# Start-up of the fused attention and MoE kernel: constant setup split across engines, with weight loads and semaphore thresholds rearranged

A Trainium2 kernel in raw Bass, reviewed for correctness before it was run.

## The reference

~~~python
import numpy as np
import jax
import jax.numpy as jnp
def _softmax(x, axis=-1):
    return jax.nn.softmax(x, axis=axis)
def _gelu(x):
    return jax.nn.gelu(x, approximate=True)
def _silu(x):
    return jax.nn.silu(x)
def _sigmoid(x):
    return jax.nn.sigmoid(x)
def _layernorm(x, axis=-1, eps=1e-05):
    m = jnp.mean(x, axis=axis, keepdims=True)
    v = jnp.var(x, axis=axis, keepdims=True)
    return (x - m) / jnp.sqrt(v + eps)
def _scatter_add(tgt, idx, src, axis=0):
    return tgt.at[idx].add(src)
def _segment_sum(src, seg, n):
    return jax.ops.segment_sum(src, seg, n)
kernel_name = 'mk_seq_preln_d1_jaxref_r8_dd3721'
def setup_inputs(seed: int=0):
    np.random.seed(seed)
    _w = jnp.asarray
    def _L0_attn_setup():
        import jax, jax.numpy as jnp
        import numpy as np
        B, L, D_IN, D_OUT, H, WIN = (1, 256, 128, 128, 16, 64)
        D_H = D_OUT // H
        key = jax.random.key(seed)
        ks = jax.random.split(key, 5)
        s = 0.02
        return {'x': jax.random.normal(ks[0], (B, L, D_IN), dtype=jnp.float32), 'Wq': jax.random.normal(ks[1], (D_IN, D_OUT), dtype=jnp.float32) * s, 'Wk': jax.random.normal(ks[2], (D_IN, D_OUT), dtype=jnp.float32) * s, 'Wv': jax.random.normal(ks[3], (D_IN, D_OUT), dtype=jnp.float32) * s, 'Wo': jax.random.normal(ks[4], (D_OUT, D_IN), dtype=jnp.float32) * s}
    _L0_attn_in = _L0_attn_setup()
    def _L0_ffn_setup():
        import jax, jax.numpy as jnp
        import numpy as np
        TOP_K = 2
        CAPACITY_FACTOR = 1.0
        key = jax.random.key(seed)
        ks = jax.random.split(key, 4)
        sl, bs, hs, ffn, E = (256, 8, 128, 512, 8)
        x = jax.random.normal(ks[0], (sl, bs, hs), dtype=jnp.float32)
        w_router = jax.random.normal(ks[1], (hs, E), dtype=jnp.float32) * 0.02
        w1 = jax.random.normal(ks[2], (E, hs, ffn), dtype=jnp.float32) * 0.02
        w2 = jax.random.normal(ks[3], (E, ffn, hs), dtype=jnp.float32) * 0.02
        bias = jnp.zeros((1, 1, hs), dtype=jnp.float32)
        return {'x': x, 'w_router': w_router, 'w1': w1, 'w2': w2, 'bias': bias}
    _L0_ffn_in = _L0_ffn_setup()
    _d = {'L0_attn_x': _L0_attn_in['x'], 'L0_attn_Wq': _L0_attn_in['Wq'], 'L0_attn_Wk': _L0_attn_in['Wk'], 'L0_attn_Wv': _L0_attn_in['Wv'], 'L0_attn_Wo': _L0_attn_in['Wo'], 'L0_ffn_w_router': _L0_ffn_in['w_router'], 'L0_ffn_w1': _L0_ffn_in['w1'], 'L0_ffn_w2': _L0_ffn_in['w2'], 'L0_ffn_bias': _L0_ffn_in['bias']}
    _x0 = _d['L0_attn_x']
    _d['L0_attn_x'] = jax.random.normal(jax.random.fold_in(jax.random.key(seed), 1), (8, 1024, 128), dtype=_x0.dtype)
    del _x0
    return _d
def reference(L0_attn_x, L0_attn_Wq, L0_attn_Wk, L0_attn_Wv, L0_attn_Wo, L0_ffn_w_router, L0_ffn_w1, L0_ffn_w2, L0_ffn_bias):
    def _L0_attn_ref(x, Wq, Wk, Wv, Wo):
        import jax, jax.numpy as jnp
        import numpy as np
        B, L, D_IN, D_OUT, H, WIN = (1, 256, 128, 128, 16, 64)
        D_H = D_OUT // H
        Bx, Lx, _ = x.shape
        W = min(WIN, Lx)
        scale = D_H ** (-0.5)
        def split_heads(t):
            return t.reshape(Bx, Lx, H, D_H).transpose(0, 2, 1, 3)
        q = split_heads(x @ Wq)
        k = split_heads(x @ Wk)
        v = split_heads(x @ Wv)
        offsets = jnp.arange(W) - (W - 1)
        idx = jnp.arange(Lx)[:, None] + offsets[None, :]
        invalid = idx < 0
        idx = jnp.clip(idx, 0, Lx - 1)
        k_win = jnp.take(k, idx, axis=2)
        v_win = jnp.take(v, idx, axis=2)
        scores = jnp.einsum('bhld,bhlwd->bhlw', q, k_win) * scale
        scores = jnp.where(invalid[None, None, :, :], -jnp.inf, scores)
        attn = jax.nn.softmax(scores, axis=-1)
        ctx = jnp.einsum('bhlw,bhlwd->bhld', attn, v_win)
        ctx = ctx.transpose(0, 2, 1, 3).reshape(Bx, Lx, D_OUT)
        return ctx @ Wo
    def _L0_ffn_ref(x, w_router, w1, w2, bias):
        import jax, jax.numpy as jnp
        import numpy as np
        TOP_K = 2
        CAPACITY_FACTOR = 1.0
        sl, bs, hs = x.shape
        E = w_router.shape[1]
        xf = x.reshape(-1, hs)
        T = xf.shape[0]
        capacity = int(CAPACITY_FACTOR * TOP_K * T / E)
        scores = jax.nn.softmax(xf @ w_router, axis=-1)
        expert_weights, top_experts = jax.lax.top_k(scores, TOP_K)
        flat_e = top_experts.reshape(-1)
        flat_w = expert_weights.reshape(-1)
        N = flat_e.shape[0]
        order = jnp.argsort(flat_e, stable=True)
        bin_ids = flat_e[order]
        tpe = jnp.zeros((E,), jnp.int32).at[flat_e].add(1)
        starts = jnp.cumsum(tpe) - tpe
        offsets = jnp.arange(N) - starts[bin_ids]
        valid = offsets < capacity
        slot = jnp.where(valid, bin_ids * capacity + offsets, E * capacity)
        src = order // TOP_K
        xb = jnp.zeros((E * capacity + 1, hs), x.dtype).at[slot].set(xf[src])
        xb = xb[:-1].reshape(E, capacity, hs)
        h = jax.nn.gelu(jnp.einsum('ech,ehf->ecf', xb, w1))
        y = jnp.einsum('ecf,efh->ech', h, w2).reshape(E * capacity, hs)
        yv = jnp.where(valid[:, None], y[jnp.minimum(slot, E * capacity - 1)], 0.0)
        out = jnp.zeros((T, hs), x.dtype).at[src].add(flat_w[order][:, None] * yv)
        return out.reshape(sl, bs, hs) + bias
    x = L0_attn_x
    x = x + _L0_attn_ref(_layernorm(x, axis=-1), L0_attn_Wq, L0_attn_Wk, L0_attn_Wv, L0_attn_Wo)
    x = x + _L0_ffn_ref(_layernorm(x, axis=-1), L0_ffn_w_router, L0_ffn_w1, L0_ffn_w2, L0_ffn_bias)
    return x
_drawn_inputs = setup_inputs
def setup_inputs(seed=0):
    import zlib
    import numpy as np
    out = dict(_drawn_inputs(seed))
    spreads = {'L0_ffn_bias': (0.0, 0.1)}
    factors = {'L0_attn_Wq': 8.0,
     'L0_attn_Wk': 8.0,
     'L0_attn_Wv': 8.0,
     'L0_attn_Wo': 7.971,
     'L0_ffn_w_router': 5.303,
     'L0_ffn_w1': 4.756,
     'L0_ffn_w2': 4.689}
    for name, (base, spread) in spreads.items():
        noise = np.random.default_rng([zlib.crc32(name.encode()), seed]).standard_normal(out[name].shape)
        drawn = base * np.exp(spread * noise) if base else spread * noise
        out[name] = jnp.asarray(drawn.astype(out[name].dtype))
    for name, factor in factors.items():
        out[name] = (out[name] * factor).astype(out[name].dtype)
    return out
~~~

## The kernel before

This version passed the check below.

Parts that the change does not touch are left out, as marked.

~~~python
import concourse.bass as bass
from concourse import mybir
from contextlib import ExitStack
F32 = mybir.dt.float32
F32R = mybir.dt.float32r
BF16 = mybir.dt.bfloat16
I32 = mybir.dt.int32
U32 = mybir.dt.uint32
ALU = mybir.AluOpType
ACT = mybir.ActivationFunctionType
AX = mybir.AxisListType
BATCH, SEQ, D = 8, 1024, 128
H, DH, WIN = 16, 8, 64
E, TOPK, F = 8, 2, 512
T = BATCH * SEQ
CAP = TOPK * T // E
P = 128
NTILE = T // P
NPAIR = NTILE // 2
PAIRS_PER_SEQ = SEQ // (2 * P)
GROUP = SEQ // P
NGROUP = NTILE // GROUP
BLK = WIN
UNITS = 8
HP = H // 2
QUADS = 4
HQ = H // QUADS
VW = 2 * DH + 2
ROW = D + E + 1
SPP = CAP // P
LEAD = 3
FRONT = 4
NEG = -1.0e30
EPS = 1e-5
MAGIC = float(0x5F3759DF)
LOWEST = -104.0
FC = F // P
ROUTED_AT = PAIRS_PER_SEQ - 2
START = 2
CHUNKS = SPP // 4
ADDED = 16 * 4 * CHUNKS // 2
def moe_block_kernel(nc, x, wq, wk, wv, wo, w_router, w1, w2, bias, out):
    ctx = ExitStack()
    with ctx:
        def sb(name, shape, dt=F32):
            return ctx.enter_context(nc.sbuf_tensor(name, shape, dt))
        def sem(name):
            return ctx.enter_context(nc.semaphore(name))
        slots_dram = nc.dram_tensor("slots_dram", (E * CAP, ROW), F32, kind="Internal").ap()
        rows_sb = sb("rows_sb", [P, FRONT + NTILE, ROW])
        logits_sb = sb("logits_sb", [P, FRONT + NTILE, E])
        wq_sb = sb("wq_sb", [P, D])
        wk_sb = sb("wk_sb", [P, D])
        wv_sb = sb("wv_sb", [P, D])
        wo_sb = sb("wo_sb", [HP * DH, 2, D])
        wr_sb = sb("wr_sb", [P, E])
        bias_sb = sb("bias_sb", [P, D])
        ident = sb("ident", [P, P])
        headmask = sb("headmask", [P, H])
        quadmask = sb("quadmask", [P, 2, HQ])
        window = sb("window", [BLK, 3, P])
        before = sb("before", [P, P], BF16)
        ones = sb("ones", [P, P], BF16)
        erank = sb("erank", [P, E])
        eslot = sb("eslot", [P, E])
# ... lines 66 to 76 left out
        qT = sb("qT", [P, 2, 2, 2 * P])
        kT = sb("kT", [P, QUADS, 4 * PAIRS_PER_SEQ + 1, P])
        v_sb = sb("v_sb", [P, 2, 4, HP, VW])
        qbd = [[sb(f"qbd{s}{half}", [P, 2, HQ, BLK]) for half in range(2)] for s in range(2)]
        negmax = sb("negmax", [P, 4, 4])
        probs = sb("probs", [P, 4, 4, P])
        probsT = sb("probsT", [P, 2, 4, P])
        rden = sb("rden", [P, 2, 2 * HP])
        ctx_sb = sb("ctx_sb", [P, 2, 3 * HP, DH])
        ctxT = sb("ctxT", [HP * DH, 2, 2, 2, BLK])
        xbias = sb("xbias", [P, 2, 2, D])
        r_m = sb("r_m", [P, GROUP])
# ... lines 89 to 91 left out
        r_oh = sb("r_oh", [P, 2, GROUP, E])
        r_sel = sb("r_sel", [P, GROUP + 1, E], BF16)
        r_pos = sb("r_pos", [P, GROUP, E])
        r_cnt = sb("r_cnt", [P, E])
        send_rows = sb("send_rows", [P, GROUP, ROW])
        slot_id = sb("slot_id", [P, 2, GROUP], I32)
        w1_sb = sb("w1_sb", [P, 2, F])
        w2_sb = sb("w2_sb", [P, 2, FC, D])
        with nc.sbuf_tensor("empty_rows", [P, SPP, ROW], F32) as empty_rows:
# ... lines 101 to 105 left out
        with nc.sbuf_tensor("x_sb", [P, FRONT + NTILE + 2 * 3, D], F32) as x_sb:
            pass
        hT = sb("hT", [P, 2, FC, 4 * P])
        bank = [ctx.enter_context(nc.psum_tensor(f"bank{i}", [P, 512], F32)) for i in range(8)]
        scores = bank[0:4]
        pt_ps = bank[4]
        o_ps = bank[5:7]
        misc = bank[7]
        last_rows = rows_sb[:, FRONT + NTILE - GROUP:, :]
        last_normed = rows_sb[:, FRONT + NTILE - 2:, 0:D]
        COUNTS = 256
        CTX_T, ATT = 0, 256
        def ctx_view(s):
            return o_ps[s][:, 0:2 * HP * VW].rearrange("p (j c) -> p j c", c=VW)
        ld_w = sem("ld_w")
        ld_x = [sem(f"ld_x{i}") for i in range(2)]
        c_pool = sem("c_pool")
        ld_mask = sem("ld_mask")
        c_dve = sem("c_dve")
        dve_chain = sem("dve_chain")
        d_init = sem("d_init")
        s_xn = sem("s_xn")
        s_xn2 = sem("s_xn2")
        s_xnT = sem("s_xnT")
        s_xnT_sb = sem("s_xnT_sb")
        s_qk = sem("s_qk")
        s_q_sb = sem("s_q_sb")
# ... lines 133 to 188 left out
        def keys_out(copy, m, quads):
            for g in quads:
                q = slice(32 * g, 32 * g + 32)
                blocks = misc[q, 2 * P:4 * P].rearrange("p (t b j) -> p t b j", t=2, b=2)
                for odd in range(2):
                    windows = kT[q, g, bass.ds(m % PAIRS_PER_SEQ * 4 + odd, 4), odd * BLK:odd * BLK + BLK]
                    last = copy(windows.rearrange("p (t w) j -> p t w j", t=2),
                                blocks[:, :, odd, :].unsqueeze(2).to_broadcast([32, 2, 2, BLK]))
            return last
        @block.sync
        def _(sp):
            xr = x.rearrange("b (s p) d -> p (b s) d", p=P)
            sp.dma_start(x_sb[:, FRONT:FRONT + 16, :], xr[:, 0:16, :]).then_inc(ld_x[0], 16)
            for src, dst in ((wq, wq_sb), (wk, wk_sb), (wv, wv_sb), (w_router, wr_sb)):
                sp.dma_start(dst[:, :], src).then_inc(ld_w, 16)
            wo4 = wo.rearrange("(j two d) n -> two j d n", two=2, d=DH)
            for two in range(2):
                for j in range(HP):
                    sp.dma_start(wo_sb[j * DH:(j + 1) * DH, two, :], wo4[two, j]).then_inc(ld_w, 16)
            sp.dma_start(bias_sb[:, :], bias.rearrange("a b d -> (a b) d").to_broadcast([P, D])).then_inc(ld_w, 16)
            sp.dma_start(x_sb[:, FRONT + 16:FRONT + NTILE, :], xr[:, 16:NTILE, :]).then_inc(ld_x[1], 16)
            sp.wait_ge(c_pool, 20)
            for e in range(E):
                sp.dma_start(slots_dram[e * CAP:(e + 1) * CAP, :].rearrange("(p j) w -> p (j w)", p=P),
                             empty_rows[:, :, :].rearrange("p j w -> p (j w)")).then_inc(d_init, 16)
            sp.dma_start(out[T:T + CAP, :].rearrange("(p j) w -> p j w", p=P),
                         empty_rows[:, :, 0:D]).then_inc(d_init, 16)
            out_tiles = out[0:T, :].rearrange("(t p) d -> p t d", p=P)
            def keep_rows(n):
                sp.wait_ge(s_xn2, n + 1)
                sp.dma_start(rows_sb[:, bass.ds(2 * n, 2), 0:D], xn2[:, :, :]).then_inc(s_rows, 16)
            def stage(g, n):
                sp.wait_ge(s_rows, START + 16 * (n + 1))
                sp.sem_inc(s_turn_sp, 1)
                sp.wait_ge(s_slot, g + 1)
                sp.dma_start(send_rows[:, :, :],
                             rows_sb[:, bass.ds(FRONT + g * GROUP, GROUP), :]).then_inc(s_send, 16)
            def put_out(n):
                sp.wait_ge(s_xbias, n + 1)
                sp.dma_start(out_tiles[:, bass.ds(2 * n, 2), :],
                             xbias[:, bass.ds(n % 2, 1)].rearrange("p o s d -> p (o s) d")).then_inc(s_out, 16)
            def pair(n, g=None):
# ... lines 231 to 234 left out
            keep_rows(0)
            walk(sp, pair)
            put_out(NPAIR - 1)
            keep_rows(NPAIR)
# ... lines 239 to 241 left out
            def load_weights(e, r):
                sp.dma_start(w1_sb[:, r:r + 1, :], w1_e[:, bass.ds(e, 1), :]).then_inc(ld_e[r], 16)
                sp.dma_start(w2_sb[:, r:r + 1, :, :], w2_e[:, bass.ds(e, 1)]).then_inc(ld_e[r], 16)
            def load_slots(e, r):
                for c in range(CHUNKS):
                    sp.dma_start(xg[:, r:r + 1, 4 * c:4 * c + 4, :].rearrange("p o j w -> p o (j w)"),
                                 slots_e[:, bass.ds(e, 1), 4 * c * ROW:4 * (c + 1) * ROW]).then_inc(ld_g[r][c], 16)
            load_weights(0, 0)
            load_weights(1, 1)
            sp.wait_ge(s_out, START + 16 * NPAIR)
            sp.wait_ge(d_init, 16 * (E + 1))
            sp.wait_ge(s_scat, 16 * TOPK * NTILE)
            load_slots(0, 0)
            load_slots(1, 1)
            with sp.Fori(1, E // 2) as ee:
                for r in range(2):
                    sp.wait_ge(f_y, CHUNKS * (2 * ee - 1 + r))
                    sp.sem_inc(s_turn_sp, 1)
                    load_weights(2 * ee + r, r)
                    for i in range(2):
                        sp.wait_ge(f_add[i], ADDED * (2 * ee - 1 + r))
                        sp.sem_inc(s_turn_sp, 1)
                    load_slots(2 * ee + r, r)
        @block.gpsimd
        def _(pool):
            pool.memset(ident[:, :], 0.0).then_inc(c_pool, 1)
            pool.memset(headmask[:, :], 1.0).then_inc(c_pool, 1)
            pool.memset(window[:, :, :], 0.0).then_inc(c_pool, 1)
            pool.memset(before[:, :], 1.0).then_inc(c_pool, 1)
            pool.wait_ge(c_pool, 4)
            pool.affine_select(out=ident[:, :], in_=ident[:, :], compare_op=ALU.not_equal, fill=1.0, base=0,
                               pattern=[[-1, P]], channel_multiplier=1).then_inc(c_pool, 1)
            pool.affine_select(out=headmask[:, :], in_=headmask[:, :], compare_op=ALU.is_ge, fill=0.0, base=0,
                               pattern=[[-DH, H]], channel_multiplier=1).then_inc(c_pool, 1)
            pool.affine_select(out=before[:, :], in_=before[:, :], compare_op=ALU.is_gt, fill=0.0, base=0,
                               pattern=[[1, P]], channel_multiplier=-1).then_inc(c_pool, 1)
            pool.wait_ge(c_pool, 7)
            pool.affine_select(out=headmask[:, :], in_=headmask[:, :], compare_op=ALU.is_ge, fill=0.0,
                               base=DH - 1, pattern=[[DH, H]], channel_multiplier=-1).then_inc(c_pool, 1)
            for w, blk in enumerate((0, 1, 0)):
                own, other = slice(blk * BLK, blk * BLK + BLK), slice((1 - blk) * BLK, (1 - blk) * BLK + BLK)
                pool.affine_select(out=window[:, w, own], in_=window[:, w, own], compare_op=ALU.is_ge,
                                   fill=NEG, base=0, pattern=[[-1, BLK]], channel_multiplier=1).then_inc(c_pool, 1)
                pool.affine_select(out=window[:, w, other], in_=window[:, w, other], compare_op=ALU.is_gt,
                                   fill=NEG, base=0, pattern=[[1, BLK]], channel_multiplier=-1).then_inc(c_pool, 1)
            pool.wait_ge(c_pool, 14)
            pool.memset(window[:, 2, BLK:], NEG).then_inc(c_pool, 1)
            def late_constants():
                pool.memset(empty_rows[:, :, :], 0.0).then_inc(c_pool, 1)
                pool.iota(rows_sb[:, FRONT:FRONT + NTILE, ROW - 1].bitcast(I32), pattern=[[P, NTILE]], base=0,
                          channel_multiplier=1).then_inc(c_pool, 1)
                pool.iota(erank[:, :], pattern=[[-1, E]], base=E, channel_multiplier=0,
                          allow_small_or_imprecise_dtypes=True).then_inc(c_pool, 1)
                pool.iota(eslot[:, :], pattern=[[CAP, E]], base=0, channel_multiplier=0,
                          allow_small_or_imprecise_dtypes=True).then_inc(c_pool, 1)
                pool.wait_ge(c_pool, 19)
                pool.iota(empty_rows[:, :, ROW - 1].bitcast(I32), pattern=[[1, SPP]], base=T,
                          channel_multiplier=SPP).then_inc(c_pool, 1)
            def spread_queries(m, s):
                for half in range(2):
                    q = qT[:, half, bass.ds(m % 2, 1), s * P:(s + 1) * P].rearrange("p o (b q) -> p (o b) q", b=2)
                    heads = quadmask[:, half, :].unsqueeze(1).unsqueeze(3)
                    last = pool.tensor_tensor(out=qbd[s][half][:, :, :, :],
                                              in0=q.unsqueeze(2).to_broadcast([P, 2, HQ, BLK]),
                                              in1=heads.to_broadcast([P, 2, HQ, BLK]), op=ALU.mult)
                last.then_inc(s_qbd, 1)
            def send(rows, tiles):
                for j in tiles:
# ... lines 310 to 320 left out
                    pool.wait_ge(s_send, 16 * g + 16)
                    pool.sem_inc(s_turn_pool, 1)
                    send(send_rows, range(GROUP // 2))
                pool.wait_ge(s_scores, UNITS * n + 8)
                spread_queries(n + 1, 1)
            def leave(n):
                pool.wait_ge(s_x2, START + 2 * n + 2)
                pool.wait_ge(s_out, START + 16 * n)
                pool.tensor_tensor(out=xbias[:, bass.ds(n % 2, 1)].rearrange("p o s d -> p (o s) d"),
                                   in0=x_sb[:, bass.ds(2 * n + FRONT, 2), :],
                                   in1=bias_sb[:, :].unsqueeze(1).to_broadcast([P, 2, D]),
                                   op=ALU.add).then_inc(s_xbias, 1)
            pool.wait_ge(c_dve, 2)
            pool.wait_ge(s_q_sb, 1)
            spread_queries(0, 0)
            spread_queries(0, 1)
            late_constants()
            pool.wait_ge(ld_w, 16 * 21)
            pair(0)
            with pool.Fori(1, PAIRS_PER_SEQ) as n:
                pair(n)
                leave(n - 1)
            pool.wait_ge(d_init, 16 * (E + 1))
            with pool.Fori(1, BATCH) as b:
                for i in range(PAIRS_PER_SEQ):
                    n = b * PAIRS_PER_SEQ + i
                    pair(n, b - 1 if i == ROUTED_AT + 1 else None)
                    leave(n - 1)
                send(send_rows, range(GROUP // 2, GROUP))
                pool.wait_ge(s_scat, 16 * TOPK * GROUP * b)
# ... lines 351 to 367 left out
                            compute_op=ALU.add).then_inc(f_add[c % 2], 16)
                pool.wait_ge(f_add[0], ADDED * (2 * ee + r + 1))
                pool.sem_inc(s_turn_pool, 1)
                pool.wait_ge(f_add[1], ADDED * (2 * ee + r + 1))
                pool.sem_inc(f_added, 1)
            pool.wait_ge(s_out, START + 16 * NPAIR)
            with pool.Fori(0, E // 2) as ee:
                for r in range(2):
                    add_results(ee, r)
        @block.scalar
        def _(act):
            act.wait_ge(c_pool, 15)
            act.wait_ge(c_dve, 1)
            for g in range(QUADS):
                other = slice(BLK, P) if g < QUADS // 2 else slice(0, BLK)
                of_pairs = kT[other, g, 0:4 * PAIRS_PER_SEQ, :].rearrange("p (i b) j -> p i b j", b=2)
                for blk in range(2):
                    act.dma_start(of_pairs[:, 1 - blk:, blk, :],
                                  window[:, blk:blk + 1, :].to_broadcast([BLK, 2 * PAIRS_PER_SEQ - (1 - blk), P])
                                  ).then_inc(ld_mask, 16)
                act.dma_start(kT[other, g, 0, :], window[:, 2, :]).then_inc(ld_mask, 16)
            def query_key(m):
                act.wait_ge(s_qk, m + 1)
                for half in range(2):
                    f = slice(half * P // 2, (half + 1) * P // 2)
                    last = nc.scalar.activation(qT[f, half, bass.ds(m % 2, 1), :].rearrange("p o q -> p (o q)"),
                                                misc[f, 0:2 * P], ACT.Copy, scale=float(DH) ** -0.5)
                last.then_inc(s_q_sb, 1)
                keys_out(nc.scalar.copy, m, range(QUADS // 2)).then_inc(s_k01_sb, 1)
            def values(m):
                act.wait_ge(s_v, m + 1)
                low, high = slice(0, BLK), slice(BLK, P)
                def put(half, ring, windows, t):
                    v = v_sb[half, bass.ds(ring, 1), windows, :, 0:2 * DH].rearrange("p o w j c -> p (o w) j c")
                    tile = misc[half, t * P:(t + 1) * P].rearrange("p (j c) -> p j c", j=HP).unsqueeze(1)
                    return nc.scalar.activation(v, tile.to_broadcast([BLK, windows.stop - windows.start, HP, 2 * DH]),
                                                ACT.Copy)
                put(low, m % 2, slice(0, 2), 0)
# ... lines 406 to 409 left out
            def exps(n, k):
                act.wait_ge(s_max, UNITS * n + k + 1)
                for c in range(4):
                    last = nc.scalar.activation(probs[:, k % 4, c, :], scores[k % 4][:, c * P:(c + 1) * P], ACT.Exp,
                                                bias=negmax[:, k % 4, c:c + 1])
                last.then_inc(s_exp, 1)
            def context_T(n, s):
                act.wait_ge(s_ctxT, 2 * n + s + 1)
                nc.scalar.activation(ctxT[:, s, :, :, :],
                                     o_ps[s][0:HP * DH, CTX_T:CTX_T + 2 * P].rearrange(
                                         "p (b h q) -> p h b q", b=2, h=2), ACT.Copy).then_inc(s_ctxT_sb, 1)
            def router_T(n):
                act.wait_ge(s_xn2T, START + n + 1)
                nc.scalar.activation(xn2T[:, :], misc[:, 0:2 * P], ACT.Copy).then_inc(s_xn2T_sb, 1)
            def gate_exps(g):
                act.wait_ge(s_shift, g + 1)
                nc.scalar.activation(r_ex[:, :, :], r_sh[:, :, :], ACT.Exp).then_inc(s_rexp, 1)
            def pair(n, g=None, first=False):
# ... lines 428 to 432 left out
                    if k == 1 and not first:
                        context_T(n - 1, 1)
                    if k == 1:
                        query_key(n + 1)
                    if k == 3:
                        values(n + 1)
                    if k == 3 and g is not None:
                        gate_exps(g)
                    if k == 5:
                        router_T(n)
                    if k == 6:
                        context_T(n, 0)
            act.wait_ge(c_dve, 2)
            query_key(0)
            values(0)
            for k in range(LEAD):
                exps(0, k)
            pair(0, first=True)
            walk(act, pair)
            context_T(NPAIR - 1, 1)
            router_T(NPAIR)
            router_T(NPAIR + 1)
            gate_exps(NGROUP - 1)
            def slots_hi(q, c):
                act.wait_ge(f_xT, q + 1)
                nc.scalar.activation(xT_hl[:, c % 2, 0, :], pt_ps[:, :], ACT.Copy).then_inc(f_xT_hi, 1)
            def experts(ee, last=False):
                for c in range(2 * CHUNKS):
                    q = ee * 2 * CHUNKS + c
                    for f in range(FC):
                        act.wait_ge(f_h, q * FC + f + 1)
                        nc.scalar.activation(hT[:, c % 2, f, :], bank[f][:, :], ACT.Gelu_apprx_tanh).then_inc(f_gelu, 1)
                    if not (last and c == 2 * CHUNKS - 1):
                        slots_hi(q + 1, c + 1)
            slots_hi(0, 0)
            with act.Fori(0, E // 2 - 1) as ee:
                experts(ee)
            experts(E // 2 - 1, last=True)
        @block.vector
        def _(dve):
# ... lines 473 to 480 left out
            def norms(chain, first, second, steps, normed=xn2):
                tiles = [x_sb[:, bass.ds(2 * a + FRONT + s, 1), :].rearrange("p o d -> p (o d)")
                         for a in (first, second) if a is not None for s in range(2)]
                w = len(tiles)
                v, y, a = veps[:, 0:w], rs_y[:, 0:w], rs_a[:, 0:w]
                mean, diff = meanvar[:, 0:w, 0], meanvar[:, 0:w, 1]
                for step in steps:
# ... lines 488 to 518 left out
                    else:
                        i = 0
                        for which, dst, done in ((first, xn, s_xn), (second, normed, s_xn2)):
                            if which is None:
                                continue
                            for s in range(2):
                                last = nc.vector.tensor_scalar(dst[:, s, :], tiles[i], meanvar[:, i, 0:1],
                                                               rs_y[:, i:i + 1], ALU.subtract, ALU.mult)
                                i += 1
                            last.then_inc(done, 1)
            ALL = range(16)
            def prep_T(m):
                dve.wait_ge(s_xnT, m + 1)
                nc.vector.tensor_copy(xnT[:, :], misc[:, 0:2 * P]).then_inc(s_xnT_sb, 1)
            def keys(m):
                dve.wait_ge(s_q_sb, m + 1)
                keys_out(nc.vector.tensor_copy, m, range(QUADS // 2, QUADS)).then_inc(s_k23_sb, 1)
            def score_max(n, k):
                dve.wait_ge(s_scores, UNITS * n + k + 1)
# ... lines 538 to 583 left out
            def shift(chain, g, part):
                lg = logits_sb[:, bass.ds(FRONT + g * GROUP, GROUP), :]
                if part == 0:
                    chain.mark(nc.vector.tensor_reduce(r_m[:, :], lg, AX.X, ALU.max))
# ... lines 588 to 596 left out
            def gates(chain, g, part):
                if part == 0:
                    chain.wait()
                    nc.vector.tensor_tensor(out=r_sel[:, 0:GROUP, :], in0=r_oh[:, 0, :, :], in1=r_oh[:, 1, :, :],
                                            op=ALU.add).then_inc(s_sel, 1)
                    dve.wait_ge(s_rexp, g + 1)
# ... lines 603 to 606 left out
                else:
                    chain.wait()
                    nc.vector.tensor_tensor(out=rows_sb[:, bass.ds(FRONT + g * GROUP, GROUP), D:D + E], in0=r_ex[:, :, :],
                                            in1=r_m[:, :].unsqueeze(2).to_broadcast([P, GROUP, E]), op=ALU.mult)
            def positions(chain, g, part):
                if part == 0:
                    dve.wait_ge(s_pos, g + 1)
                    pos = misc[:, COUNTS:COUNTS + (GROUP + 1) * E].rearrange("p (t e) -> p t e", e=E)
                    chain.mark(nc.vector.tensor_tensor(out=r_pos[:, :, :], in0=pos[:, 0:GROUP, :],
                                                       in1=r_cnt[:, :].unsqueeze(1).to_broadcast([P, GROUP, E]),
                                                       op=ALU.add))
                    chain.wait()
                    chain.mark(nc.vector.tensor_tensor(out=r_cnt[:, :], in0=pos[:, GROUP, :], in1=r_cnt[:, :],
                                                       op=ALU.add))
                    return
# ... lines 622 to 647 left out
                elif at == 2:
                    for part in ("others", "largest", "equal"):
                        pick(chain, 1, part)
                elif at == 3:
                    for part in ("ranks", "first", "mark"):
                        pick(chain, 1, part)
                elif at == 4:
                    for part in range(3):
                        gates(chain, g, part)
                elif at == 7:
                    for part in range(6):
                        positions(chain, g, part)
            nc.vector.memset(x_sb[:, 0:FRONT, :], 0.0)
            nc.vector.memset(x_sb[:, FRONT + NTILE:, :], 0.0)
            nc.vector.memset(kT[:, :, :, :], 0.0)
            nc.vector.memset(ones[:, :], 1.0)
            nc.vector.memset(ctx_sb[:, :, 2 * HP:, :], 0.0)
            nc.vector.memset(v_sb[:, :, :, :, 2 * DH:], 1.0)
            nc.vector.memset(v_sb[BLK:, 0, 0, :, 0:2 * DH], 0.0)
            nc.vector.memset(r_sel[:, GROUP, :], 0.0)
            nc.vector.memset(r_cnt[:, :], 0.0).then_inc(c_dve, 1)
            for i, free in enumerate((s_x2, s_xn2T, s_lg_sb, s_pt_sb, s_rows, s_out, s_sent, f_added)):
                nc.vector.memset(scratch[:, i:i + 1], 0.0).then_inc(free, START)
            nc.vector.memset(scratch[:, 15:16], 0.0).then_inc(f_y_sb, 2)
            dve.wait_ge(c_dve, 1)
            chain = Chain(0)
            dve.wait_ge(ld_x[0], 16)
            norms(chain, 0, None, ALL)
            dve.wait_ge(c_pool, 8)
            for half in range(2):
                f, other = (slice(h * BLK, (h + 1) * BLK) for h in (half, 1 - half))
                nc.vector.tensor_reduce(quadmask[f, half, :], headmask[f, :].rearrange("p (g h) -> p h g", g=QUADS),
                                        AX.X, ALU.add)
                nc.vector.memset(quadmask[other, half, :], 1.0)
                one_hot = ident[other, other].unsqueeze(1).to_broadcast([BLK, 8, BLK])
                last = nc.vector.tensor_copy(qT[other, half, :, :].rearrange("p r (b q) -> p (r b) q", q=BLK), one_hot)
            last.then_inc(c_dve, 1)
            prep_T(0)
            keys(0)
            dve.wait_ge(s_xnT, 1)
            norms(chain, 1, None, ALL)
            for k in range(LEAD):
                score_max(0, k)
            norms(chain, 2, -2, range(8))
            PRE = chain.steps
            PRE -= 1
            PER, ROUTE_STEPS = 15 + 2, 2 + 10 + 2 + 6
            def norm_step(chain, n, slot):
                if slot >= 8:
                    norms(chain, n + 3, n - 1, (slot - 8,))
                else:
                    norms(chain, n + 2, n - 2, (slot + 8,))
            def pair(n, g=None, first=False):
                chain = Chain(n * PER + PRE + ROUTE_STEPS * pair.routed + (1 if first else 0))
                for k in range(UNITS):
                    probs_T(n, k)
                    if k == 1:
                        prep_T(n + 1)
                    if k == 4:
                        dve.wait_ge(s_x2, START + 2 * n)
# ... lines 708 to 723 left out
                    if k == 5:
                        normalise(chain, n, 0)
                    if g is not None:
                        route(chain, g, k)
                    if k == 7:
                        logits(n)
                        residual(n, 0)
                assert chain.steps == (PER if not first else PER - 1) + (0 if g is None else ROUTE_STEPS)
            pair.routed = 0
            pair(0, first=True)
            pair(1)
            dve.wait_ge(ld_x[1], 16)
            dve.wait_ge(c_pool, 20)
            with dve.Fori(2, PAIRS_PER_SEQ) as n:
                pair(n)
            with dve.Fori(1, BATCH) as b:
                pair.routed = b - 1
                with dve.Fori(0, ROUTED_AT) as i:
                    pair(b * PAIRS_PER_SEQ + i)
                pair(b * PAIRS_PER_SEQ + ROUTED_AT, b - 1)
                pair.routed = b
                pair(b * PAIRS_PER_SEQ + ROUTED_AT + 1)
            chain = Chain(NPAIR * PER + PRE + ROUTE_STEPS * (BATCH - 1))
            normalise(chain, NPAIR - 1, 1)
            dve.wait_ge(s_xn2T, START + NPAIR)
# ... lines 749 to 804 left out
        def _(pe):
            mm = nc.tensor.matmul
            def prep_T(m):
                pe.wait_ge(s_xn, m + 1)
                for s in range(2):
                    last = nc.tensor.transpose(misc[:, s * P:(s + 1) * P], xn[:, s, :], ident[:, :])
                last.then_inc(s_xnT, 1)
            def query_key(m):
                pe.wait_ge(s_xnT_sb, m + 1)
                mm(misc[:, 0:2 * P], wq_sb[:, :], xnT[:, :], start=True, stop=True)
                mm(misc[:, 2 * P:4 * P], wk_sb[:, :], xnT[:, :], start=True, stop=True).then_inc(s_qk, 1)
            def values(m):
                pe.wait_ge(s_k01_sb, m + 1)
                pe.wait_ge(s_k23_sb, m + 1)
                for t in range(2):
                    last = mm(misc[:, t * P:(t + 1) * P], xnT[:, t * P:(t + 1) * P], wv_sb[:, :], start=True, stop=True)
                last.then_inc(s_v, 1)
            def score(m, k):
                s, blk, half = k // 4, (k // 2) % 2, k % 2
                if k % 4 == 0:
                    pe.wait_ge(s_qbd, 2 * m + s + 1)
# ... lines 826 to 828 left out
                for c in range(4):
                    j = 4 * half + c
                    h = 2 * j % HQ
                    keys = kT[:, 2 * j // HQ, bass.ds(m % PAIRS_PER_SEQ * 4 + 2 * s + blk, 1), :]
                    last = mm(scores[k % 4][:, c * P:(c + 1) * P],
                              qbd[s][half][:, blk, h:h + 2, :].rearrange("p h q -> p (h q)"),
                              keys.rearrange("p o j -> p (o j)"), start=True, stop=True)
                last.then_inc(s_scores, 1)
# ... lines 837 to 842 left out
            def weighted(n, k):
                s, blk, half = k // 4, (k // 2) % 2, k % 2
                pe.wait_ge(s_pt_sb, START + UNITS * n + k + 1)
                if k == 0:
# ... lines 847 to 849 left out
                for c in range(4):
                    j = 4 * half + c
                    v = v_sb[:, bass.ds(n % 2, 1), 2 * s + blk, j, 0:2 * DH + 1].rearrange("p o c -> p (o c)")
                    last = mm(ctx_view(s)[:, blk * HP + j, 0:2 * DH + 1], probsT[:, k % 2, c, :], v, start=True, stop=True)
                last.then_inc(s_pv, 1)
            def context_T(n, s):
                pe.wait_ge(s_ctx, 2 * n + s + 1)
                for blk in range(2):
                    last = nc.tensor.transpose(o_ps[s][:, CTX_T + blk * P:CTX_T + (blk + 1) * P],
                                               ctx_sb[:, s, blk * HP:(blk + 2) * HP, :].rearrange("p j d -> p (j d)"),
                                               ident[:, :])
                last.then_inc(s_ctxT, 1)
# ... lines 862 to 866 left out
                last.then_inc(s_att, 1)
            def router_T(n, normed=xn2):
                pe.wait_ge(s_xn2, n + 1)
                for s in range(2):
                    last = nc.tensor.transpose(misc[:, s * P:(s + 1) * P], normed[:, s, :], ident[:, :])
                last.then_inc(s_xn2T, 1)
            def router(n):
                for s in range(2):
                    last = mm(misc[:, s * E:(s + 1) * E], xn2T[:, s * P:(s + 1) * P], wr_sb[:, :], start=True, stop=True)
                last.then_inc(s_lg, 1)
            pe.wait_ge(c_pool, 5)
            prep_T(0)
            pe.wait_ge(ld_w, 16 * 21)
            query_key(0)
            values(0)
            pe.wait_ge(c_dve, 2)
            pe.wait_ge(ld_mask, 16 * 3 * QUADS)
            for k in range(LEAD):
                score(0, k)
            pe.wait_ge(s_v_sb, 1)
            def counts(g):
                pe.wait_ge(s_sel, g + 1)
                sel = r_sel[:, :, :].rearrange("p t e -> p (t e)")
                W = (GROUP + 1) * E
                mm(misc[:, COUNTS:COUNTS + W], before[:, :], sel, start=True, stop=False)
                for back in range(1, GROUP + 1):
                    last = mm(misc[:, COUNTS + back * E:COUNTS + W], ones[:, :], sel[:, 0:W - back * E], start=False, stop=(back == GROUP))
                last.then_inc(s_pos, 1)
            def pair(n, g=None, first=False):
                for k in range(UNITS):
# ... lines 897 to 905 left out
                    if k == 0:
                        pe.wait_ge(s_lg_sb, START + n)
                        prep_T(n + 1)
                    if k == 1:
                        if not first:
# ... lines 911 to 916 left out
                    if k == 5:
                        pe.wait_ge(s_v_sb, n + 2)
                        router_T(n)
                    if k == 6:
                        context_T(n, 0)
                        pe.wait_ge(s_xn2T_sb, n + 1)
                        if g is not None:
                            counts(g)
                        router(n)
                    if k == 7:
                        project(n, 0)
            pair(0, first=True)
            pe.wait_ge(c_pool, 20)
            walk(pe, pair)
            weighted(NPAIR - 1, UNITS - 1)
            context_T(NPAIR - 1, 1)
            project(NPAIR - 1, 1)
            pe.wait_ge(s_lg_sb, START + NPAIR)
            router_T(NPAIR)
            pe.wait_ge(s_xn2T_sb, NPAIR + 1)
            router(NPAIR)
            pe.wait_ge(s_lg_sb, START + NPAIR + 1)
            router_T(NPAIR + 1, last_normed)
            pe.wait_ge(s_xn2T_sb, NPAIR + 2)
            router(NPAIR + 1)
            pe.wait_ge(s_lg_sb, START + NPAIR + 2)
            counts(NGROUP - 1)
            PARTS = ((0, 0), (0, 1), (1, 0))
# ... lines 945 to 992 left out
_INS = ["L0_attn_x", "L0_attn_Wq", "L0_attn_Wk", "L0_attn_Wv", "L0_attn_Wo", "L0_ffn_w_router",
        "L0_ffn_w1", "L0_ffn_w2", "L0_ffn_bias"]
def kernel(**inputs):
# ... lines 996 to 1001 left out
    for name in _INS:
        a = _np.ascontiguousarray(inputs[name])
        arrays[f"in_{name}"] = a
        args.append(nc.dram_tensor(f"in_{name}", a.shape, _mybir.dt.from_np(a.dtype), kind="ExternalInput").ap())
    out = nc.dram_tensor("out_0", (T + CAP, D), _mybir.dt.float32, kind="ExternalOutput").ap()
# ... lines 1007 to 1010 left out
~~~

## The change

The change shortens the prologue before the first attention pair. The q, k and v weights get their own semaphore, so the first projections no longer wait for the output, router and bias loads. Clearing `kT` is divided: Pool clears quads 0 and 1, and VectorE clears only the 32-partition strips of quads 2 and 3 that neither keys nor mask rows occupy. VectorE's other constant memsets move behind the first layer norm and transpose copy, and the `c_pool`, `c_dve` and `ld_w` thresholds are renumbered to match.

~~~diff
--- before.py
+++ after.py
@@ -116,8 +116,9 @@
         COUNTS = 256
         CTX_T, ATT = 0, 256
         def ctx_view(s):
             return o_ps[s][:, 0:2 * HP * VW].rearrange("p (j c) -> p j c", c=VW)
+        ld_qkv = sem("ld_qkv")
         ld_w = sem("ld_w")
         ld_x = [sem(f"ld_x{i}") for i in range(2)]
         c_pool = sem("c_pool")
         ld_mask = sem("ld_mask")
@@ -198,17 +199,18 @@
         @block.sync
         def _(sp):
             xr = x.rearrange("b (s p) d -> p (b s) d", p=P)
             sp.dma_start(x_sb[:, FRONT:FRONT + 16, :], xr[:, 0:16, :]).then_inc(ld_x[0], 16)
-            for src, dst in ((wq, wq_sb), (wk, wk_sb), (wv, wv_sb), (w_router, wr_sb)):
-                sp.dma_start(dst[:, :], src).then_inc(ld_w, 16)
+            for src, dst in ((wq, wq_sb), (wk, wk_sb), (wv, wv_sb)):
+                sp.dma_start(dst[:, :], src).then_inc(ld_qkv, 16)
+            sp.dma_start(wr_sb[:, :], w_router).then_inc(ld_w, 16)
             wo4 = wo.rearrange("(j two d) n -> two j d n", two=2, d=DH)
             for two in range(2):
                 for j in range(HP):
                     sp.dma_start(wo_sb[j * DH:(j + 1) * DH, two, :], wo4[two, j]).then_inc(ld_w, 16)
             sp.dma_start(bias_sb[:, :], bias.rearrange("a b d -> (a b) d").to_broadcast([P, D])).then_inc(ld_w, 16)
             sp.dma_start(x_sb[:, FRONT + 16:FRONT + NTILE, :], xr[:, 16:NTILE, :]).then_inc(ld_x[1], 16)
-            sp.wait_ge(c_pool, 20)
+            sp.wait_ge(c_pool, 21)
             for e in range(E):
                 sp.dma_start(slots_dram[e * CAP:(e + 1) * CAP, :].rearrange("(p j) w -> p (j w)", p=P),
                              empty_rows[:, :, :].rearrange("p j w -> p (j w)")).then_inc(d_init, 16)
             sp.dma_start(out[T:T + CAP, :].rearrange("(p j) w -> p j w", p=P),
@@ -285,17 +287,18 @@
                 pool.affine_select(out=window[:, w, other], in_=window[:, w, other], compare_op=ALU.is_gt,
                                    fill=NEG, base=0, pattern=[[1, BLK]], channel_multiplier=-1).then_inc(c_pool, 1)
             pool.wait_ge(c_pool, 14)
             pool.memset(window[:, 2, BLK:], NEG).then_inc(c_pool, 1)
+            pool.memset(kT[:, 0:2, :, :], 0.0).then_inc(c_pool, 1)
             def late_constants():
                 pool.memset(empty_rows[:, :, :], 0.0).then_inc(c_pool, 1)
                 pool.iota(rows_sb[:, FRONT:FRONT + NTILE, ROW - 1].bitcast(I32), pattern=[[P, NTILE]], base=0,
                           channel_multiplier=1).then_inc(c_pool, 1)
                 pool.iota(erank[:, :], pattern=[[-1, E]], base=E, channel_multiplier=0,
                           allow_small_or_imprecise_dtypes=True).then_inc(c_pool, 1)
                 pool.iota(eslot[:, :], pattern=[[CAP, E]], base=0, channel_multiplier=0,
                           allow_small_or_imprecise_dtypes=True).then_inc(c_pool, 1)
-                pool.wait_ge(c_pool, 19)
+                pool.wait_ge(c_pool, 20)
                 pool.iota(empty_rows[:, :, ROW - 1].bitcast(I32), pattern=[[1, SPP]], base=T,
                           channel_multiplier=SPP).then_inc(c_pool, 1)
             def spread_queries(m, s):
                 for half in range(2):
@@ -329,14 +332,14 @@
                 pool.tensor_tensor(out=xbias[:, bass.ds(n % 2, 1)].rearrange("p o s d -> p (o s) d"),
                                    in0=x_sb[:, bass.ds(2 * n + FRONT, 2), :],
                                    in1=bias_sb[:, :].unsqueeze(1).to_broadcast([P, 2, D]),
                                    op=ALU.add).then_inc(s_xbias, 1)
-            pool.wait_ge(c_dve, 2)
+            pool.wait_ge(c_dve, 1)
             pool.wait_ge(s_q_sb, 1)
             spread_queries(0, 0)
             spread_queries(0, 1)
             late_constants()
-            pool.wait_ge(ld_w, 16 * 21)
+            pool.wait_ge(ld_w, 16 * 18)
             pair(0)
             with pool.Fori(1, PAIRS_PER_SEQ) as n:
                 pair(n)
                 leave(n - 1)
@@ -376,10 +379,11 @@
                     add_results(ee, r)
         @block.scalar
         def _(act):
             act.wait_ge(c_pool, 15)
-            act.wait_ge(c_dve, 1)
-            for g in range(QUADS):
+            for g in (2, 3, 0, 1):
+                if g == 0:
+                    act.wait_ge(c_pool, 16)
                 other = slice(BLK, P) if g < QUADS // 2 else slice(0, BLK)
                 of_pairs = kT[other, g, 0:4 * PAIRS_PER_SEQ, :].rearrange("p (i b) j -> p i b j", b=2)
                 for blk in range(2):
                     act.dma_start(of_pairs[:, 1 - blk:, blk, :],
@@ -441,9 +445,8 @@
                     if k == 5:
                         router_T(n)
                     if k == 6:
                         context_T(n, 0)
-            act.wait_ge(c_dve, 2)
             query_key(0)
             values(0)
             for k in range(LEAD):
                 exps(0, k)
@@ -656,21 +659,13 @@
                         gates(chain, g, part)
                 elif at == 7:
                     for part in range(6):
                         positions(chain, g, part)
-            nc.vector.memset(x_sb[:, 0:FRONT, :], 0.0)
-            nc.vector.memset(x_sb[:, FRONT + NTILE:, :], 0.0)
-            nc.vector.memset(kT[:, :, :, :], 0.0)
-            nc.vector.memset(ones[:, :], 1.0)
-            nc.vector.memset(ctx_sb[:, :, 2 * HP:, :], 0.0)
-            nc.vector.memset(v_sb[:, :, :, :, 2 * DH:], 1.0)
-            nc.vector.memset(v_sb[BLK:, 0, 0, :, 0:2 * DH], 0.0)
-            nc.vector.memset(r_sel[:, GROUP, :], 0.0)
-            nc.vector.memset(r_cnt[:, :], 0.0).then_inc(c_dve, 1)
+            nc.vector.memset(kT[96:128, 2, :, :], 0.0)
+            nc.vector.memset(kT[64:96, 3, :, :], 0.0)
             for i, free in enumerate((s_x2, s_xn2T, s_lg_sb, s_pt_sb, s_rows, s_out, s_sent, f_added)):
                 nc.vector.memset(scratch[:, i:i + 1], 0.0).then_inc(free, START)
             nc.vector.memset(scratch[:, 15:16], 0.0).then_inc(f_y_sb, 2)
-            dve.wait_ge(c_dve, 1)
             chain = Chain(0)
             dve.wait_ge(ld_x[0], 16)
             norms(chain, 0, None, ALL)
             dve.wait_ge(c_pool, 8)
@@ -680,10 +675,20 @@
                                         AX.X, ALU.add)
                 nc.vector.memset(quadmask[other, half, :], 1.0)
                 one_hot = ident[other, other].unsqueeze(1).to_broadcast([BLK, 8, BLK])
                 last = nc.vector.tensor_copy(qT[other, half, :, :].rearrange("p r (b q) -> p (r b) q", q=BLK), one_hot)
+                if half == 0:
+                    prep_T(0)
             last.then_inc(c_dve, 1)
-            prep_T(0)
+            nc.vector.memset(x_sb[:, 0:FRONT, :], 0.0)
+            nc.vector.memset(x_sb[:, FRONT + NTILE:, :], 0.0)
+            nc.vector.memset(ones[:, :], 1.0)
+            nc.vector.memset(ctx_sb[:, :, 2 * HP:, :], 0.0)
+            nc.vector.memset(v_sb[:, :, :, :, 2 * DH:], 1.0)
+            nc.vector.memset(v_sb[BLK:, 0, 0, :, 0:2 * DH], 0.0)
+            nc.vector.memset(r_sel[:, GROUP, :], 0.0)
+            nc.vector.memset(r_cnt[:, :], 0.0).then_inc(c_dve, 1)
+            dve.wait_ge(c_dve, 2)
             keys(0)
             dve.wait_ge(s_xnT, 1)
             norms(chain, 1, None, ALL)
             for k in range(LEAD):
@@ -732,9 +737,9 @@
             pair.routed = 0
             pair(0, first=True)
             pair(1)
             dve.wait_ge(ld_x[1], 16)
-            dve.wait_ge(c_pool, 20)
+            dve.wait_ge(c_pool, 21)
             with dve.Fori(2, PAIRS_PER_SEQ) as n:
                 pair(n)
             with dve.Fori(1, BATCH) as b:
                 pair.routed = b - 1
@@ -875,13 +880,14 @@
                     last = mm(misc[:, s * E:(s + 1) * E], xn2T[:, s * P:(s + 1) * P], wr_sb[:, :], start=True, stop=True)
                 last.then_inc(s_lg, 1)
             pe.wait_ge(c_pool, 5)
             prep_T(0)
-            pe.wait_ge(ld_w, 16 * 21)
+            pe.wait_ge(ld_qkv, 16 * 3)
             query_key(0)
             values(0)
             pe.wait_ge(c_dve, 2)
             pe.wait_ge(ld_mask, 16 * 3 * QUADS)
+            pe.wait_ge(ld_w, 16 * 18)
             for k in range(LEAD):
                 score(0, k)
             pe.wait_ge(s_v_sb, 1)
             def counts(g):
@@ -925,9 +931,9 @@
                         router(n)
                     if k == 7:
                         project(n, 0)
             pair(0, first=True)
-            pe.wait_ge(c_pool, 20)
+            pe.wait_ge(c_pool, 21)
             walk(pe, pair)
             weighted(NPAIR - 1, UNITS - 1)
             context_T(NPAIR - 1, 1)
             project(NPAIR - 1, 1)
~~~

## The check

The check is the build for the chip, then a run in the instruction-level simulator with its race detector on. The run must end, and the outputs must be finite and agree with the reference within bounds. The ways it can end:

A. it passes
B. a data race: two accesses to the same memory (SBUF, PSUM or DRAM) that nothing orders, a PSUM bank conflict among them
C. a semaphore race: a wait that different increments can meet, or an increment or clear that is not ordered with a wait and can change what the wait sees
D. deadlock or hang: instructions wait on each other for ever, whether the build finds the cycle, the simulator stops, or the run times out
E. NaN or inf turns up in an output or on the way
F. wrong values: finite, but they differ from the reference by more than the check allows
G. a read of memory that was never written or still holds another tile's data, or an access out of bounds
H. the build refuses the kernel: no space, an operand or instruction that the hardware rules do not allow, or a check of the builder such as low-precision accumulation
I. the chip stops the program with an error

## The review, before the run

**`kT` coverage (least trusted place).** The old code cleared everything with `memset(kT[:, :, :, :], 0.0)`. Now Pool clears `kT[:, 0:2, :, :]`, and VectorE clears `kT[96:128, 2, :, :]` and `kT[64:96, 3, :, :]`. The remaining regions depend on the mask DMAs and `keys_out`.

- Quads 2 and 3, partitions 0–63: the mask DMAs write windows 2,4,…,14, then 1,3,…,15, then window 0. This covers every window that is read.
- Quad 2, partitions 64–95, and quad 3, partitions 96–127: only `keys_out` writes here, at `bass.ds(m % PAIRS_PER_SEQ * 4 + odd, 4)` and columns `odd * BLK:odd * BLK + BLK`.
  - `odd=0` covers windows 4i..4i+3, columns 0–63, so windows 0–15 over all pairs.
  - `odd=1` covers windows 4i+1..4i+4, columns 64–127, so windows 1–16.
  - Window 0, columns 64–127 is never written. It is the missing previous block at the start of a sequence, and it was finite only because of the full memset.

The reader is `score(0, 1)`, with s=0, blk=0, half=1. There j=4..7, so `2 * j // HQ` is 2,2,3,3, and the window index is 0. It streams `kT[:, 2, 0, :]` over all 128 partitions and columns. Partitions 64–95, columns 64–127 have never been written.

The NEG mask rows cannot help, because NaN plus NEG is NaN. Columns 64–127 of the score become NaN, and exp and the context follow. Quads 0 and 1 are safe because Pool clears their key partitions too. `score(0, 0)` is therefore clean, and the fault appears at the second unit. No visible code writes that strip, and `kT` is a persistent allocation.

**Order of `kT` writers.** Pool's memset is increment 16. ScalarE waits `c_pool, 16` before its quad 0 and 1 DMAs and before its key copies. VectorE's strips are disjoint from the DMAs and from its own key writes. PE waits `c_dve, 2` and `ld_mask, 16 * 3 * QUADS`. Safe.

**`c_pool`.** 4+3+1+6+1 = 15, the `kT` memset makes 16, four late constants make 20, and the final iota makes 21. The inner wait of 20 and the outer waits of 21 agree. Waiting for 15 or 16 amid consecutive Pool instructions follows the existing pattern for 5 and 8.

**`ld_qkv` and `ld_w`.** There are three QKV loads, and 1+16+1 = 18 others. Both waits use full totals. PE waits for 18 before any output projection or router matmul. Safe.

**`c_dve`.** Increment 1 is the last one-hot copy, increment 2 the `r_cnt` memset. Pool needs only `quadmask` and `qT`, so 1 suffices. ScalarE's dropped waits are harmless for `qT`: it writes `qT[0:64, 0]` and `qT[64:128, 1]`, while VectorE writes the other two quarters.

**`v_sb`.** ScalarE's `values(0)` waits on PE, which waits on `s_k23_sb`. VectorE raises that only after `dve.wait_ge(c_dve, 2)`, so the `v_sb` memsets are ordered before it.

**`x_sb` edges.** `norms(chain, 0, …)` and `norms(chain, 1, …)` read loaded tiles only. `norms(chain, 2, -2, …)` reads the front padding after the memsets and the `c_dve` wait. Safe.

**`misc` PSUM bank.** Transpose, copy, projection and evacuation remain chained by `s_xnT`, `s_xnT_sb`, `s_qk` and `s_q_sb`. The concurrent key copies use partitions 0–63 and 64–127, which are different quadrants; the Trainium skill's PSUM page allows that.

**Deadlock.** `prep_T(0)` on VectorE needs `s_xn` and `c_pool` 5, both already reachable. ScalarE's wait for 16 depends only on Pool's earlier work. There is no cycle.

**Build.** The new memset start partitions are 96, 64 and 0, each within its tensor. Nothing looks illegal.

The first bad event is a read of never-written SBUF. It could be reported as NaN instead, since the simulator fills such bytes with NaN.

A 0.03, B 0.03, C 0.01, D 0.01, E 0.37, F 0.01, G 0.52, H 0.01, I 0.01

Forecast: G.

## The result

The version read memory that it had not written, or went out of bounds.

~~~text
RuntimeError: Attempt to read data for sbuf tensor kT (id: 34) accessed memory that's partially uninitialized
~~~

## The repair

A later version passed the same check. Against the failing version:

~~~diff
--- before.py
+++ after.py
@@ -656,18 +656,20 @@
                         pick(chain, 1, part)
                 elif at == 4:
                     for part in range(3):
                         gates(chain, g, part)
                 elif at == 7:
                     for part in range(6):
                         positions(chain, g, part)
             nc.vector.memset(kT[96:128, 2, :, :], 0.0)
             nc.vector.memset(kT[64:96, 3, :, :], 0.0)
+            nc.vector.memset(kT[64:96, 2, 0, :], 0.0)
+            nc.vector.memset(kT[96:128, 3, 0, :], 0.0)
             for i, free in enumerate((s_x2, s_xn2T, s_lg_sb, s_pt_sb, s_rows, s_out, s_sent, f_added)):
                 nc.vector.memset(scratch[:, i:i + 1], 0.0).then_inc(free, START)
             nc.vector.memset(scratch[:, 15:16], 0.0).then_inc(f_y_sb, 2)
             chain = Chain(0)
             dve.wait_ge(ld_x[0], 16)
             norms(chain, 0, None, ALL)
             dve.wait_ge(c_pool, 8)
             for half in range(2):
                 f, other = (slice(h * BLK, (h + 1) * BLK) for h in (half, 1 - half))
~~~

## Why

**The fault.** The earlier version cleared all of `kT` with `memset(kT[:, :, :, :], 0.0)`. The change replaced this with three smaller clears: `kT[:, 0:2, :, :]` on Pool, and `kT[96:128, 2, :, :]` and `kT[64:96, 3, :, :]` on VectorE. In quads 2 and 3, the strips that hold keys (partitions 64–95 of quad 2, 96–127 of quad 3) were left to `keys_out`.

`keys_out` does not fill those strips. It writes `kT[q, g, bass.ds(m % PAIRS_PER_SEQ * 4 + odd, 4), odd * BLK:odd * BLK + BLK]`. `PAIRS_PER_SEQ` is 1024 // 256 = 4, so the window base is 0, 4, 8 or 12:

- `odd = 0` writes windows 0 to 15, columns 0–63.
- `odd = 1` writes windows 1 to 16, columns 64–127.

Window 0, columns 64–127, is therefore never written in any pair. It stands for the block before the start of a sequence, which does not exist. The mask DMAs for these quads go to `slice(0, BLK)`, partitions 0–63, so they miss the strips too.

**How the message comes about.** `score(0, 0)` has half = 0 and j = 0..3, so `2 * j // HQ` is 0, 0, 1, 1. Pool cleared those quads whole. `score(0, 1)` has s = 0, blk = 0, half = 1. Its window index is 0, and j = 4..7 gives quads 2, 2, 3, 3. The matmul streams the whole window across all partitions. Window 0 of quad 2 is written everywhere except partitions 64–95, columns 64–127, which matches "partially uninitialized" for `kT`.

Ordering is not the cause. Before the scores, PE has passed `s_k01_sb`, `s_k23_sb`, `c_dve` 2 and the full `ld_mask` count. The missing bytes have no writer at all.

**The repair.** It adds `memset(kT[64:96, 2, 0, :], 0.0)` and `memset(kT[96:128, 3, 0, :], 0.0)`, which cover the gap in both quads. VectorE itself later overwrites columns 0–63 with real keys in `keys(0)`. Columns 64–127 stay zero for every sequence, because nothing writes them afterwards.

This is a cure. Zero is the value the earlier version kept there. A zero key adds nothing to the score, and `window[:, 2, BLK:]` supplies `NEG`, so those positions get no weight.

The repair touches nothing else. The `ld_qkv` split, the `c_pool`, `c_dve` and `ld_w` renumbering, ScalarE's new DMA order and the postponed memsets all stay in the version that passed.

**Not settled.** The message names the tensor but no instruction, partition or column. That the first refused read is the quad 2 matmul of `score(0, 1)` follows from code order. A version with only one of the two new memsets was not run; by the arithmetic above, the other quad would still fail.

## On a chip

It could, depending on what the bytes hold: the strip is read at the first block of all eight sequences, and `NEG` of -1.0e30 swallows ordinary finite leftovers, but NaN or inf would, and products near 1e30 could, spoil the scores of the heads in quads 2 and 3. This rests on the kernel's code; nothing shown says what unwritten SBUF holds on a chip, and it was not run there.

## The review in hindsight

The review was right. The deciding step was not to assume that `keys_out` fills the key strip but to list its windows for each `odd`: "`odd=1` covers windows 4i+1..4i+4, columns 64–127, so windows 1–16." That leaves window 0, columns 64–127, without a writer.

It then found a reader instead of stopping at the gap. It worked out that `score(0, 1)` uses quads 2 and 3 at window 0, while `score(0, 0)` stays within the quads that Pool clears. It also checked that the mask rows lie on other partitions. The repair clears window 0 on these partitions, all 128 columns, and its twin in quad 3, which covers the gap.

Its account of NaN passing through exp and the context was not run, because the simulator refused the read first. The review allowed for both outcomes and put G ahead of E, so this is no flaw in the finding.

## What to carry to other kernels

When a full clear is narrowed to the parts that no other code is thought to write, list what each remaining writer covers in the trips that finish before a given read, in every dimension, and subtract that from what the read touches. Look first at the ends of a shifted or overlapping window: here two copies offset by one window left one half-window at the start with no writer. A mask added to the score does not make the masked operand safe to leave unwritten, because the matmul still reads it.
